# A change to a kernel

A Trainium2 kernel in raw Bass. Each change is traced through the code before it is run; then its result is given, and at the end why.

## The inputs

From the reference program:

~~~python
kernel_name = 'mk_adaln_d1_jaxref_r4_8d4f0b'
~~~

The reference program's inputs, by name, type and shape:

~~~text
L0_attn_x: float32 [8, 512, 256]
L0_attn_Wq: float32 [256, 256]
L0_attn_bq: float32 [256]
L0_attn_Wk: float32 [256, 256]
L0_attn_bk: float32 [256]
L0_attn_Wv: float32 [256, 256]
L0_attn_bv: float32 [256]
L0_attn_Wo: float32 [256, 256]
L0_attn_bo: float32 [256]
L0_ffn_weight: float32 [256, 256]
L0_ffn_bias: float32 [256]
L0_c: float32 [8, 256]
L0_wmod: float32 [256, 1536]
~~~

## The kernel

This version passes the check below. Parts that the changes do not touch are left out, as marked.

~~~python
from contextlib import ExitStack
import concourse.bass as bass
from concourse import mybir
ALU = mybir.AluOpType
ACT = mybir.ActivationFunctionType
F32 = mybir.dt.float32
F32R = mybir.dt.float32r
F8 = mybir.dt.float8e4
I32 = mybir.dt.int32
AX_X = mybir.AxisListType.X
P = 128
HEADS = 16
LN_EPS = 1e-5
BLOCK = 32
FP6_MAX = 7.5
MX_EPS = 1e-30
TO_E4M3 = 64.0
TIE_DOWN = -(2.0 ** -21) / TO_E4M3
def adaln_block(nc, x, wq, bq, wk, bk, wv, bv, wo, bo, wf, bf, cond, wmod, out):
    B, L, D = x.shape
    NT = L // P
    NC = D // P
    DH = D // HEADS
    HC = HEADS // NC
    INV_SCALE = 1.0 / float(DH) ** 0.5
    NB = D // BLOCK
    MODS = wmod.shape[1] // D
    assert P % DH == 0 and L == 512 and D == 256
    OFFS = [0]
    while 2 * max(OFFS[-1], 1) < L or OFFS[-1] == 0:
        OFFS.append(max(1, 2 * OFFS[-1]))
    NO = len(OFFS)
    assert NO == 10
    SLOT = [2 * (n % 4) + n // 4 for n in range(8)] + [8, 10]
    NS = 11
    REST = NS
    SLOTS = NS + 1
    SCOL = 192
    CHUNKS = SLOTS // 4
    QK_POOL = [3, 6, 7, 9]
    QK_DVE = [n for n in range(NO) if n not in QK_POOL]
    V_EARLY = 2
    V_AT, HT_AT, XDT_AT, FFN_AT, SUM_AT = [0, 0, 1, 2], 3, 7, [9, 9, 9, 10], [5, 6, 10]
    QK_AT = {0: [2], 1: [4], 2: [5], 3: [8]}
    QUANT_AT, DEQUANT_AT, RESULT_AT = 3, 5, 9
    PV_POOL = [0, 2, 4, 6, 8]
    PV_DVE = [n for n in range(NO) if n not in PV_POOL]
    ORDER = [0, 1, REST] + list(range(2, NO))
    SETS = [[0, 1, 2, 3], [4, 5, 6, 7], [8, 9]]
    GABO, GA, GB, GBBF, CB, SB = range(6)
    NROWS, NATT = 6, 2
    rows_dram = nc.dram_tensor("mod_rows", [B, NROWS, D], F32, kind="Internal")
    cols_dram = nc.dram_tensor("mod_cols", [B, P, 2 * NC], F32, kind="Internal")
    with ExitStack() as ctx:
        def sb(name, shape, dt=F32):
            return ctx.enter_context(nc.sbuf_tensor(name, shape, dt))
        def sem(name):
            return ctx.enter_context(nc.semaphore(name))
        ps01, ps23, ps45, ps67 = (ctx.enter_context(nc.psum_tensor(f"ps{i}", [P, 2, 512], F32)) for i in range(4))
        ident = sb("ident", [P, P])
# ... lines 61 to 102 left out
        stats2 = sb("stats2", [P, NT, 6])
# ... lines 104 to 122 left out
        x_res_b = sb("x_res_b", [P, NT, D])
        x1 = sb("x1", [P, NT, D])
        x1_b = sb("x1_b", [P, NT, D])
# ... lines 126 to 134 left out
        outb = sb("outb", [P, NT, D])
# ... lines 136 to 147 left out
        s_rowsa = sem("attention_rows_loaded")
        s_rowsf = sem("ffn_rows_loaded")
        s_xres = sem("x_res_loaded")
        s_out = sem("out_stored")
# ... lines 152 to 154 left out
        s_ln2 = sem("layer_norm2_dve_step")
# ... lines 156 to 181 left out
        s_acc0 = sem("acc_started")
        s_pv = sem("pv_product_done")
        s_pvadd = sem("pv_dve_step")
        s_pvpool = sem("pv_pool_added")
        s_o = sem("attention_out_ready")
        s_wog = sem("wo_gated")
        s_wfg = sem("wf_gated")
        s_xrb = sem("x_res_biased")
        s_yp = sem("y_in_psum")
        s_x1 = sem("x1_ready")
        s_x1b = sem("x1_biased")
        s_post = sem("post_dve_step")
        s_x1n = sem("x1_norm_ready")
        s_mod = sem("x1_norm_scaled")
        s_h2 = sem("h2_ready")
# ... lines 197 to 201 left out
        s_ffp = sem("ffn_in_psum")
        s_outb = sem("out_ready")
        CONST_SUM = 5 + 4 * NC
        CONST_BC = CONST_SUM + 3
        CONST_ALL = CONST_BC + NO - 1
        SETUP_COLS, SETUP_ROWS = 12, 19
        NLN1, NRS1, NLN2, NRS2 = 3, 2, 3, 2
        NPOST = 3
        NSM = 5
        TILE = [(t // 2, (t % 2) * D) for t in range(NT)]
        QK_N, QP_N, PV_N = len(QK_DVE), len(QK_POOL), NO
        PP_N, PD_N = len(PV_POOL), len(PV_DVE)
        def by_token(ps):
            return ps[:, :, :].rearrange("p k (t c) -> p (k t) c", c=D)
        def over(small, n):
            return small.unsqueeze(2).broadcast_to([small.shape[0], small.shape[1], n])
        def iterations(eng, step):
            step(-2, True, False, False, False)
            step(-1, True, True, False, False)
            step(0, True, True, True, False)
            step(1, True, True, True, True)
            with eng.Fori(2, B - 2) as b:
                step(b, True, True, True, True)
            step(B - 2, False, True, True, True)
            step(B - 1, False, False, True, True)
            step(B, False, False, False, True)
        def first(b):
            return isinstance(b, int) and b == 0
        block = ctx.enter_context(nc.Block())
        @block.sync
        def _(sp):
            sp.dma_start(cond_sb[:, :], cond).then_inc(s_small, 16)
            sp.dma_start(brow[:, 0, :], bo.partition_broadcast(B)).then_inc(s_small, 16)
            sp.dma_start(brow[:, 1, :], bf.partition_broadcast(B)).then_inc(s_small, 16)
            for i, v in enumerate((bq, bk, bv)):
                sp.dma_start(bias_rows[NC * i:NC * i + NC, :], v.rearrange("(c p) -> c p", p=P)).then_inc(s_small, 16)
            sp.dma_start(x_in[:, :, :], x[0].rearrange("(t p) c -> p t c", p=P)).then_inc(s_xin, 16)
            sp.dma_start(wmod_sb[:, :, :], wmod.rearrange("(k p) n -> p k n", p=P)).then_inc(s_wmod, 16)
            for i, v in enumerate((wq, wk, wv, wo, wf)):
                sp.dma_start(w_raw[:, i, :, :], v.rearrange("(c p) k -> p c k", p=P)).then_inc(s_wld, 16)
            sp.dma_start(x_res[:, :, :], x[0].rearrange("(t p) c -> p t c", p=P)).then_inc(s_xres, 16)
            sp.wait_ge(s_cset, SETUP_COLS)
            sp.dma_start(cols_dram.ap().rearrange("b p k -> p b k"), cols8[:, :, :]).then_inc(s_spill, 16)
            sp.wait_ge(s_cset, SETUP_ROWS)
            sp.dma_start(rows_dram.ap(), rows8[:, :, :]).then_inc(s_spill, 16)
            sp.wait_ge(s_spill, 32)
            sp.dma_start(cols[:, :], cols_dram.ap()[0]).then_inc(s_cols, 16)
            sp.dma_start(rows_att[:, :, :], rows_dram.ap()[0, 0:NATT].partition_broadcast(P)).then_inc(s_rowsa, 16)
            sp.dma_start(rows_ffn[:, :, :], rows_dram.ap()[0, NATT:].partition_broadcast(P)).then_inc(s_rowsf, 16)
            def loads(b):
                sp.wait_ge(s_xnorm, b)
                sp.dma_start(x_in[:, :, :], x[b].rearrange("(t p) c -> p t c", p=P)).then_inc(s_xin, 16)
            def col_loads(b):
                sp.wait_ge(s_hT, b)
                sp.dma_start(cols[:, :], cols_dram.ap()[b]).then_inc(s_cols, 16)
            def step(b, ahead, pre, post):
                if ahead:
                    loads(b + 3)
                if post:
                    sp.wait_ge(s_x1b, b)
                    sp.wait_ge(s_wfg, b)
                    sp.wait_ge(s_h2, b)
                    sp.dma_start(rows_ffn[:, :, :],
                                 rows_dram.ap()[b, NATT:].partition_broadcast(P)).then_inc(s_rowsf, 16)
                if ahead:
                    col_loads(b + 3)
                if post:
                    sp.wait_ge(s_outb, b)
                    sp.dma_start(out[b - 1].rearrange("(t p) c -> p t c", p=P), outb[:, :, :]).then_inc(s_out, 16)
                if pre:
                    sp.wait_ge(s_wog, b + 1)
                    sp.wait_ge(s_xrb, b + 1)
                    sp.dma_start(x_res[:, :, :], x[b + 1].rearrange("(t p) c -> p t c", p=P)).then_inc(s_xres, 16)
                    sp.dma_start(rows_att[:, :, :],
                                 rows_dram.ap()[b + 1, 0:NATT].partition_broadcast(P)).then_inc(s_rowsa, 16)
            for b in (1, 2):
                loads(b)
                col_loads(b)
            step(0, True, True, False)
            with sp.Fori(1, B - 3) as b:
                step(b, True, True, True)
            step(B - 3, False, True, True)
            step(B - 2, False, True, True)
            step(B - 1, False, False, True)
            sp.wait_ge(s_outb, B)
            sp.dma_start(out[B - 1].rearrange("(t p) c -> p t c", p=P), outb[:, :, :]).then_inc(s_out, 16)
            sp.wait_ge(s_out, 16 * B)
        @block.gpsimd
        def _(pool):
            nc.gpsimd.memset(ident[:, :], 0.0).then_inc(s_const, 1)
            pool.wait_ge(s_const, 1)
            nc.gpsimd.affine_select(out=ident[:, :], in_=ident[:, :], compare_op=ALU.not_equal, fill=1.0, base=0,
                                    pattern=[[-1, P]], channel_multiplier=1).then_inc(s_const, 1)
            nc.gpsimd.memset(tie[:, :], TIE_DOWN).then_inc(s_const, 1)
            nc.gpsimd.memset(minus_half[:, :], -0.5).then_inc(s_const, 1)
            nc.gpsimd.memset(sel_sum[:, :, :, :], 1.0).then_inc(s_const, 1)
            pool.wait_ge(s_const, 5)
            n = 5
            for half_ in range(2):
                for c in range(NC):
# ... lines 302 to 305 left out
                    n += 1
                    pool.wait_ge(s_const, n)
                    nc.gpsimd.affine_select(out=v, in_=v, compare_op=ALU.is_ge, fill=0.0, base=DH - 1 - DH * base,
                                            pattern=[[DH, 32]], channel_multiplier=-1).then_inc(s_const, 1)
# ... lines 310 to 312 left out
            for part in range(2):
                pool.wait_ge(s_const, CONST_SUM + 1 + part)
                v = sel_bc_f[:, :, :, :].rearrange("p s c (g k) -> p s (c g) k", k=DH)
                nc.gpsimd.affine_select(out=v, in_=v, compare_op=ALU.not_equal, fill=1.0, base=-16 * part,
                                        pattern=[[-32, 4], [-1, HEADS], [0, DH]],
                                        channel_multiplier=1).then_inc(s_const, 1)
            for n in range(1, NO):
                nc.gpsimd.memset(prod[:, n, :, 0:OFFS[n]], 0.0).then_inc(s_const, 1)
            def gate_projection(b):
                pool.wait_ge(s_rowsa, 16 * b + 16)
                if first(b):
                    pool.wait_ge(s_wTe, 5)
                else:
                    pool.wait_ge(s_yp, b)
                nc.gpsimd.tensor_tensor(wo_g[:, :, :], wT[:, 3, :, :],
                                        rows_att[:, GA:GA + 1, :].broadcast_to([P, NC, D]), ALU.mult).then_inc(s_wog, 1)
            def bias_x(b):
                pool.wait_ge(s_xres, 16 * b + 16)
                if not first(b):
                    pool.wait_ge(s_x1, b)
                nc.gpsimd.tensor_tensor(x_res_b[:, :, :], x_res[:, :, :],
                                        rows_att[:, GABO:GABO + 1, :].broadcast_to([P, NT, D]),
                                        ALU.add).then_inc(s_xrb, 1)
            def ffn_row(i):
                return rows_ffn[:, i - NATT:i - NATT + 1, :]
            def gate_ffn(b):
                if not first(b):
                    pool.wait_ge(s_ffp, b)
                nc.gpsimd.tensor_tensor(wf_g[:, :, :], wT[:, 4, :, :],
                                        ffn_row(GB).broadcast_to([P, NC, D]), ALU.mult).then_inc(s_wfg, 1)
            def rstd_before(b):
                pool.wait_ge(s_var1, b + 1)
                nc.gpsimd.tensor_tensor(rstd1[:, :], var1[:, :], minus_half[:, :], ALU.pow).then_inc(s_rs1, 1)
                pool.wait_ge(s_rs1, NRS1 * b + 1)
                nc.gpsimd.tensor_tensor(shift1[:, :], negmean1[:, :], rstd1[:, :], ALU.mult).then_inc(s_rs1, 1)
            def rstd_after(b):
                pool.wait_ge(s_var2, b + 1)
                nc.gpsimd.tensor_tensor(rstd2[:, :], var2[:, :], minus_half[:, :], ALU.pow).then_inc(s_rs2, 1)
                pool.wait_ge(s_rs2, NRS2 * b + 1)
                nc.gpsimd.tensor_tensor(shift2[:, :], negmean2[:, :], rstd2[:, :], ALU.mult).then_inc(s_rs2, 1)
            def qk_product(b, n):
                o = OFFS[n]
                if n == QK_POOL[0]:
                    pool.wait_ge(s_qk, 2 * NC * (b + 1))
                    if not first(b):
                        pool.wait_ge(s_sp, b)
                nc.gpsimd.tensor_tensor(prod[:, n, :, o:L], qT[:, :, o:L], kT[:, :, 0:L - o],
                                        ALU.mult).then_inc(s_prodp, 1)
            def bias_x1(b):
                pool.wait_ge(s_rowsf, 16 * b + 16)
                pool.wait_ge(s_x1, b + 1)
                nc.gpsimd.tensor_tensor(x1_b[:, :, :], x1[:, :, :], ffn_row(GBBF).broadcast_to([P, NT, D]),
                                        ALU.add).then_inc(s_x1b, 1)
            def modulate(b):
                pool.wait_ge(s_x1n, b + 1)
                nc.gpsimd.tensor_tensor(x1_norm[:, :, :], x1_norm[:, :, :], ffn_row(CB).broadcast_to([P, NT, D]),
                                        ALU.mult).then_inc(s_mod, 1)
                pool.wait_ge(s_mod, b + 1)
                nc.gpsimd.tensor_tensor(h2[:, :, :], x1_norm[:, :, :], ffn_row(SB).broadcast_to([P, NT, D]),
                                        ALU.add).then_inc(s_h2, 1)
            def pv_add(b, j):
                n = PV_POOL[j + 1]
                o = OFFS[n]
                pool.wait_ge(s_pv, PV_N * b + n + 1)
                if j:
                    pool.wait_ge(s_pvpool, (PP_N - 1) * b + j)
                nc.gpsimd.tensor_tensor(acc_pool[:, :, o:L], acc_pool[:, :, o:L], pv_pool[:, j % 2, :, o:L],
                                        ALU.add).then_inc(s_pvpool, 1)
            def step(b, norm, pre, main, post):
                if norm:
                    rstd_before(b + 2)
                if pre:
                    for n in QK_POOL[:-1]:
                        qk_product(b + 1, n)
                if post:
                    rstd_after(b - 1)
                    bias_x1(b - 1)
                    modulate(b - 1)
                    gate_ffn(b - 1)
                if main:
                    pv_add(b, 0)
                if pre:
                    qk_product(b + 1, QK_POOL[-1])
                if main:
                    pv_add(b, 1)
                    gate_projection(b)
                    pv_add(b, 2)
                    pv_add(b, 3)
                    bias_x(b)
            iterations(pool, step)
        @block.tensor
        def _(pe):
            pe.wait_ge(s_const, 3)
            pe.wait_ge(s_cset, 3)
            for k in range(NC):
                mm = nc.tensor.transpose(ps23[:, 0, B * k:B * k + B], silu[:, P * k:P * k + P], ident[0:B, 0:B])
            mm.then_inc(s_pset, 1)
            pe.wait_ge(s_aset, 2)
            pe.wait_ge(s_wmod, 16)
            for j, dst in enumerate((ps45[0:B, 0, :], ps45[0:B, 1, :], ps67[0:B, 0, :])):
                for k in range(NC):
                    mm = nc.tensor.matmul(dst, siluT[:, k, :], wmod_sb[:, k, 512 * j:512 * j + 512],
                                          start=(k == 0), stop=(k == NC - 1))
            mm.then_inc(s_pset, 1)
            pe.wait_ge(s_cset, 5)
            for j in range(2 * NC):
# ... lines 419 to 421 left out
            mm = nc.tensor.transpose(ps23[:, 1, 64:64 + 3 * NC], bias_rows[:, :], ident[0:3 * NC, 0:3 * NC])
            mm.then_inc(s_pset, 1)
            pe.wait_ge(s_wld, 80)
            for i in range(5):
# ... lines 426 to 432 left out
                for k in range(NC):
                    for c in range(NC):
                        mm = nc.tensor.transpose(ps[:, k, P * c:P * c + P], w_raw[:, i, c, P * k:P * k + P],
                                                 ident[:, :])
                mm.then_inc(s_pset, 1)
            def h_transposes(b):
                pe.wait_ge(s_xnorm, b + 1)
                if first(b):
                    pe.wait_ge(s_wTe, 5)
                else:
                    pe.wait_ge(s_vn, b)
                for t in range(NT):
                    for c in range(NC):
                        mm = nc.tensor.transpose(ps01[:, c, P * t:P * t + P], x_norm[:, t, P * c:P * c + P],
                                                 ident[:, :])
                mm.then_inc(s_hTp, 1)
            def qk(b, j):
                if j == 0:
# ... lines 451 to 459 left out
                for k in range(NC):
                    mm = nc.tensor.matmul(ps[:, j % NC, :], wT[:, j // NC, k, P * (j % NC):P * (j % NC) + P],
                                          hT[:, k, :], start=(k == 0), stop=(k == NC - 1))
                mm.then_inc(s_qkp, 1)
            def v_piece(b, piece):
                j, k = piece // NC, piece % NC
                if piece == 0:
                    pe.wait_ge(s_qk, 2 * NC * b + NC)
                mm = nc.tensor.matmul(ps01[:, j, :], wT[:, 2, k, P * j:P * j + P], hT[:, k, :],
                                      start=(k == 0), stop=(k == NC - 1))
                if piece == NC * NC - 1:
                    mm.then_inc(s_vp, 1)
            def head_sums(b, which, norm):
                pe.wait_ge(s_prod, QK_N * b + sum(n <= max(SETS[which]) for n in QK_DVE))
                pe.wait_ge(s_prodp, QP_N * b + sum(n <= max(SETS[which]) for n in QK_POOL))
                if which == 0:
                    if first(b):
# ... lines 477 to 487 left out
                if which == 2:
                    mm.then_inc(s_sp, 1)
            def scores_by_token(b, post):
                pe.wait_ge(s_s, 2 * b + 2)
                if post:
                    pe.wait_ge(s_outb, b - 1)
                for t in range(NT):
                    col = SCOL * (t % 2)
                    nc.tensor.transpose(ps23[:, t // 2, col:col + P], s_sb[:, P * t:P * t + P], ident[:, :])
                    mm = nc.tensor.transpose(ps23[:, t // 2, col + P:col + SCOL], s2_sb[:, P * t:P * t + P],
                                             ident[0:64, 0:64])
                mm.then_inc(s_T, 1)
            def weight_rows(b, post):
                pe.wait_ge(s_lo, b + 1)
                if post:
                    pe.wait_ge(s_x1, b)
                for j in range(CHUNKS):
                    dst = (ps45[:, 0, :], ps45[:, 1, :], ps67[:, 0, :])[j]
                    for t in range(NT):
                        mm = nc.tensor.transpose(
                            dst[:, P * t:P * t + P],
                            w_split[:, t, 4 * j:4 * j + 4, :, :].bitcast(F32).rearrange("p s a h -> p (s a h)"),
                            ident[:, :])
                    mm.then_inc(s_wrp, 1)
            def broadcast(b, k):
                s = REST if ORDER[k] == REST else SLOT[ORDER[k]]
                ps = (ps45, ps67)[k % 2]
                if k == 0 and first(b):
                    pe.wait_ge(s_selbc, 1)
                if k == 2 or k == 3:
                    pe.wait_ge(s_pv, PV_N * b + k - 1)
                if k == 4:
                    pe.wait_ge(s_acc0, b + 1)
                if k >= 5:
                    pe.wait_ge(s_pv, PV_N * b + k - 2)
                pe.wait_ge(s_wr, CHUNKS * b + max(s // 4 + 1, min(k + 2, CHUNKS)))
                for c in range(NC):
                    mm = nc.tensor.matmul(ps[:, c, :], sel_bc[:, s % 4, c, :], w_rows[:, s // 4, :],
                                          start=True, stop=True)
                mm.then_inc(s_bc, 1)
            def project(b):
                pe.wait_ge(s_o, b + 1)
                pe.wait_ge(s_wog, b + 1)
                for t, (k2, col) in enumerate(TILE):
                    for k in range(NC):
                        mm = nc.tensor.matmul(ps67[:, k2, col:col + D], acc[:, k, P * t:P * t + P], wo_g[:, k, :],
                                              start=(k == 0), stop=(k == NC - 1))
                mm.then_inc(s_yp, 1)
            def xd_transposes(b, pre):
                pe.wait_ge(s_xd, b + 1)
                if pre:
                    pe.wait_ge(s_qk, 2 * NC * (b + 3))
                for t in range(NT):
                    for c in range(NC):
                        mm = nc.tensor.transpose(ps23[:, c, P * t:P * t + P], xd[:, t, P * c:P * c + P], ident[:, :])
                mm.then_inc(s_xdTp, 1)
            def ffn(b, t):
                if t == 0:
                    pe.wait_ge(s_xdT, b + 1)
                    pe.wait_ge(s_wfg, b + 1)
                k2, col = TILE[t]
                for k in range(NC):
                    mm = nc.tensor.matmul(ps23[:, k2, col:col + D], xdT[:, k, P * t:P * t + P], wf_g[:, k, :],
                                          start=(k == 0), stop=(k == NC - 1))
                if t == NT - 1:
                    mm.then_inc(s_ffp, 1)
            def step(b, norm, pre, main, post):
                if pre:
                    for j in range(2 * NC):
                        qk(b + 1, j)
                if post:
                    project(b - 1)
                if pre:
                    for i in range(V_EARLY):
                        v_piece(b + 1, i)
                if main:
                    weight_rows(b, post)
                fill = [[] for _ in ORDER]
                if pre:
                    for i in range(V_EARLY, NC * NC):
                        fill[V_AT[i]] += [lambda i=i: v_piece(b + 1, i)]
                if norm:
                    fill[HT_AT] += [lambda: h_transposes(b + 2)]
                if post:
                    fill[XDT_AT] += [lambda: xd_transposes(b - 1, pre)]
                    for t in range(NT):
                        fill[FFN_AT[t]] += [lambda t=t: ffn(b - 1, t)]
                if pre:
                    for i in range(3):
                        fill[SUM_AT[i]] += [lambda i=i: head_sums(b + 1, i, norm)]
                    fill[NO] += [lambda: scores_by_token(b + 1, post)]
                for k in range(len(ORDER)):
                    if main:
                        broadcast(b, k)
                    for f in fill[k]:
                        f()
            iterations(pe, step)
        def evacuate_qk(act, b, j):
            act.wait_ge(s_qkp, 2 * NC * b + j + 1)
            if j == 0 and first(b):
                act.wait_ge(s_cset, SETUP_COLS)
            nc.scalar.activation((qT, kT)[j // NC][:, j % NC, :], (ps01, ps23)[j // NC][:, j % NC, :], ACT.Identity,
                                 bias=bias_cols[:, j:j + 1]).then_inc(s_qk, 1)
        def evacuate_v(act, b):
            if not first(b):
                act.wait_ge(s_acc0, b)
            act.wait_ge(s_vp, b + 1)
            for c in range(NC):
                ins = nc.scalar.activation(v_next[:, c, :], ps01[:, c, :], ACT.Identity,
                                           bias=bias_cols[:, 2 * NC + c:2 * NC + c + 1],
                                           accum_out=v_sum[:, c:c + 1])
            ins.then_inc(s_vn, 1)
        @block.scalar
        def _(act):
# ... lines 602 to 604 left out
            nc.scalar.activation(siluT[:, :, :], ps23[:, 0, 0:NC * B].rearrange("p (k b) -> p k b", b=B),
                                 ACT.Copy).then_inc(s_aset, 1)
            for i in range(5):
                act.wait_ge(s_pset, 4 + i)
                ps = (ps01, ps67)[i % 2]
                nc.scalar.activation(wT[:, i, :, :], ps[:, :, 0:D], ACT.Copy).then_inc(s_wTe, 1)
                if i == 0:
                    act.wait_ge(s_const, CONST_BC)
                    nc.scalar.activation(sel_bc[:, :, :, :], sel_bc_f[:, :, :, :], ACT.Copy).then_inc(s_selbc, 1)
            def norm(src, dst, rstd, shift, done):
                for t in range(NT):
                    ins = nc.scalar.activation(dst[:, t, :], src[:, t, :], ACT.Identity,
                                               scale=rstd[:, t:t + 1], bias=shift[:, t:t + 1])
                ins.then_inc(done, 1)
            def statistics_before(b):
                act.wait_ge(s_xin, 16 * b + 16)
                if not first(b):
                    act.wait_ge(s_hTp, b)
                for t in range(NT):
                    ins = nc.scalar.activation(x_norm[:, t, :], x_in[:, t, :], ACT.Identity,
                                               accum_out=sum1[:, t:t + 1])
                ins.then_inc(s_ln1, 1)
                act.wait_ge(s_ln1, NLN1 * b + 1)
                nc.scalar.activation(negmean1[:, :], sum1[:, :], ACT.Copy, scale=-1.0 / D).then_inc(s_ln1, 1)
                act.wait_ge(s_ln1, NLN1 * b + 2)
                for t in range(NT):
                    ins = nc.scalar.activation(x_norm[:, t, :], x_in[:, t, :], ACT.Square, bias=negmean1[:, t:t + 1],
                                               accum_out=sq1[:, t:t + 1])
                ins.then_inc(s_ln1, 1)
                act.wait_ge(s_ln1, NLN1 * b + 3)
                nc.scalar.activation(var1[:, :], sq1[:, :], ACT.Copy, scale=1.0 / D, bias=LN_EPS).then_inc(s_var1, 1)
            def norm_before(b):
                act.wait_ge(s_rs1, NRS1 * (b + 1))
                norm(x_in, x_norm, rstd1, shift1, s_xnorm)
            def norm_after(b):
                act.wait_ge(s_rs2, NRS2 * (b + 1))
                if not first(b):
                    act.wait_ge(s_h2, b)
                norm(x1, x1_norm, rstd2, shift2, s_x1n)
            def h_modulated(b):
                act.wait_ge(s_hTp, b + 1)
                act.wait_ge(s_cols, 16 * b + 16)
                if not first(b):
                    act.wait_ge(s_vp, b)
                for c in range(NC):
                    ins = nc.scalar.activation(hT[:, c, :], ps01[:, c, :], ACT.Identity,
                                               scale=cols[:, NC + c:NC + c + 1], bias=cols[:, c:c + 1])
                ins.then_inc(s_hT, 1)
            def step(b, norm, pre, main, post):
                if norm:
                    statistics_before(b + 2)
                if main:
                    act.wait_ge(s_sp, b + 1)
                    nc.scalar.activation(s_sb[:, :], ps01[:, 0, :], ACT.Copy).then_inc(s_s, 1)
                    nc.scalar.activation(s2_sb[:, :], ps01[0:64, 1, :], ACT.Copy).then_inc(s_s, 1)
                    act.wait_ge(s_vn, b + 1)
                    if not first(b):
                        act.wait_ge(s_pv, PV_N * b)
                    nc.scalar.activation(vT[:, :, :], v_next[:, :, :], ACT.Copy).then_inc(s_v, 1)
                    act.wait_ge(s_max, b + 1)
                    nc.scalar.activation(em[:, :, :], mx0[:, :, :], ACT.Exp, scale=-INV_SCALE).then_inc(s_em, 1)
                    act.wait_ge(s_d, b + 1)
                    nc.scalar.activation(e[:, :, :, :], d[:, :, :, :], ACT.Exp, scale=INV_SCALE).then_inc(s_e, 1)
                if pre:
                    for j in range(2 * NC):
                        evacuate_qk(act, b + 1, j)
                if main:
                    act.wait_ge(s_w, b + 1)
                    nc.scalar.activation(w_split[:, :, :, 0, :], w[:, :, :, :], ACT.Copy).then_inc(s_hi, 1)
                if norm:
                    norm_before(b + 2)
                if main:
                    for j in range(CHUNKS):
                        act.wait_ge(s_wrp, CHUNKS * b + j + 1)
                        src = (ps45[:, 0, :], ps45[:, 1, :], ps67[:, 0, :])[j]
                        nc.scalar.activation(w_rows[:, j, :], src, ACT.Copy).then_inc(s_wr, 1)
                if post:
                    norm_after(b - 1)
                if main:
                    act.wait_ge(s_bc, (NO + 1) * b + ORDER.index(REST) + 1)
                    for c in range(NC):
                        ins = nc.scalar.activation(acc[:, c, :], ps45[:, c, :], ACT.Copy, scale=v_sum[:, c:c + 1])
                    ins.then_inc(s_acc0, 1)
                if pre:
                    evacuate_v(act, b + 1)
                if norm:
                    h_modulated(b + 2)
                if post:
                    act.wait_ge(s_const, 3)
                    act.wait_ge(s_z, b)
                    nc.scalar.activation(q8[:, :], zq[:, :], ACT.Identity, bias=tie[:, 0:1],
                                         saturate=False).then_inc(s_q8, 1)
                    act.wait_ge(s_xdTp, b)
                    for c in range(NC):
                        ins = nc.scalar.activation(xdT[:, c, :], ps23[:, c, :], ACT.Copy)
                    ins.then_inc(s_xdT, 1)
            iterations(act, step)
        @block.vector
        def _(dve):
            def chain(s, per, b):
                k = [0]
                def link(ins):
                    k[0] += 1
                    ins.then_inc(s, 1)
                    dve.wait_ge(s, per * b + k[0])
                return link, k
            link, k = chain(s_cset, 0, 0)
            dve.wait_ge(s_aset, 1)
# ... lines 713 to 737 left out
            for i, m in enumerate((2, 5)):
                nc.vector.tensor_scalar(sgn[:, i, :], mod[:, m, :], 0.0, 2.0, ALU.is_ge, ALU.mult)
                link(nc.vector.tensor_scalar(mag[:, i, :], mod[:, m, :], -1.0, None, ALU.mult))
                link(nc.vector.scalar_tensor_tensor(out=mag[:, i, :], in0=mod[:, m, :], scalar=0.25,
                                                    in1=mag[:, i, :], op0=ALU.max, op1=ALU.max))
            nc.vector.tensor_scalar(rows8[:, CB, :], mod[:, 4, :], 1.0, None, ALU.add)
            link(nc.vector.tensor_copy(rows8[:, SB, :], mod[:, 3, :]))
            link(nc.vector.scalar_tensor_tensor(out=rows8[:, GA:GB + 1, :], in0=sgn[:, :, :], scalar=-1.0,
                                                in1=mag[:, :, :], op0=ALU.add, op1=ALU.mult))
            link(nc.vector.tensor_tensor(rows8[:, GABO:GBBF + 1:GBBF - GABO, :], rows8[:, GA:GB + 1, :], brow[:, :, :], ALU.mult))
            assert k[0] == SETUP_ROWS
            def variance_after(b):
                link, k = chain(s_ln2, NLN2, b)
                dve.wait_ge(s_x1, b + 1)
                for t in range(NT):
                    nc.vector.bn_stats(stats2[:, t, :], x1[:, t, :])
                link(nc.vector.engine_nop())
                nc.vector.tensor_tensor(mean2[:, :], stats2[:, :, 1], stats2[:, :, 4], ALU.add)
                nc.vector.tensor_tensor(diff2[:, :], stats2[:, :, 1], stats2[:, :, 4], ALU.subtract)
                link(nc.vector.tensor_tensor(var2[:, :], stats2[:, :, 2], stats2[:, :, 5], ALU.add))
                nc.vector.tensor_scalar(negmean2[:, :], mean2[:, :], -0.5, None, ALU.mult)
                nc.vector.tensor_scalar(var2[:, :], var2[:, :], 1.0 / D, LN_EPS, ALU.mult, ALU.add)
                link(nc.vector.scalar_tensor_tensor(out=diff2[:, :], in0=diff2[:, :], scalar=0.25, in1=diff2[:, :],
                                                    op0=ALU.mult, op1=ALU.mult))
                nc.vector.tensor_tensor(var2[:, :], var2[:, :], diff2[:, :], ALU.add).then_inc(s_var2, 1)
                assert k[0] == NLN2
            def qk_product(b, n):
                if n == QK_DVE[0]:
                    dve.wait_ge(s_qk, 2 * NC * (b + 1))
                    if not first(b):
                        dve.wait_ge(s_sp, b)
                o = OFFS[n]
                nc.vector.tensor_tensor(prod[:, n, :, o:L], qT[:, :, o:L], kT[:, :, 0:L - o],
                                        ALU.mult).then_inc(s_prod, 1)
            def residual(b):
                dve.wait_ge(s_yp, b + 1)
                dve.wait_ge(s_xrb, b + 1)
                if not first(b):
                    dve.wait_ge(s_x1b, b)
                nc.vector.tensor_tensor(x1[:, :, :], by_token(ps67), x_res_b[:, :, :], ALU.add).then_inc(s_x1, 1)
            def block_maxima(b):
                dve.wait_ge(s_h2, b + 1)
                nc.vector.tensor_reduce(amax[:, :], h2[:, :, :].rearrange("p t (g k) -> p (t g) k", k=BLOCK), AX_X,
                                        ALU.max, apply_absolute_value=True).then_inc(s_post, 1)
            def quantise(b):
                link, k = chain(s_post, NPOST, b)
                k[0] = 1
                dve.wait_ge(s_post, NPOST * b + 1)
                link(nc.vector.tensor_scalar(mx_scale[:, :], amax[:, :], TO_E4M3 / FP6_MAX, TO_E4M3 * MX_EPS,
                                             ALU.mult, ALU.max))
                link(nc.vector.reciprocal(mx_inv[:, :], mx_scale[:, :]))
                assert k[0] == NPOST
                if not first(b):
                    dve.wait_ge(s_xdTp, b)
                nc.vector.tensor_tensor(zq[:, :].rearrange("p (g k) -> p g k", k=BLOCK),
                                        h2[:, :, :].rearrange("p t (g k) -> p (t g) k", k=BLOCK),
                                        over(mx_inv[:, :], BLOCK), ALU.mult).then_inc(s_z, 1)
            def dequantise(b):
                dve.wait_ge(s_const, 1)
                dve.wait_ge(s_q8, b + 1)
                nc.vector.tensor_tensor(xd[:, :, :].rearrange("p t (g k) -> p (t g) k", k=BLOCK),
                                        q8[:, :].rearrange("p (g k) -> p g k", k=BLOCK),
                                        over(mx_scale[:, :], BLOCK), ALU.mult).then_inc(s_xd, 1)
            def result(b):
                dve.wait_ge(s_ffp, b + 1)
                dve.wait_ge(s_x1b, b + 1)
                if not first(b):
                    dve.wait_ge(s_out, 16 * b)
                nc.vector.tensor_tensor(outb[:, :, :], by_token(ps23), x1_b[:, :, :], ALU.add).then_inc(s_outb, 1)
            def scores_view(k2, order):
                v = ps23[:, k2, 0:2 * SCOL].rearrange("p (t s h) -> p t s h", t=2, h=HEADS)[:, :, 0:NS, :]
                return v.rearrange(f"p t s h -> {order}")
            def softmax_max(b):
                link, k = chain(s_sm, NSM, b)
                dve.wait_ge(s_T, b + 1)
                for k2 in range(2):
                    ins = nc.vector.tensor_reduce(mx[:, 2 * k2:2 * k2 + 2, :], scores_view(k2, "p t h s"), AX_X,
                                                  ALU.max)
                link(ins)
                nc.vector.tensor_scalar(mx0[:, :, :], mx[:, :, :], 0.0, None, ALU.max).then_inc(s_max, 1)
                dve.wait_ge(s_max, b + 1)
                for k2 in range(2):
                    ins = nc.vector.tensor_tensor(
                        d[:, 2 * k2:2 * k2 + 2, :, :], scores_view(k2, "p t s h"),
                        mx0[:, 2 * k2:2 * k2 + 2, :].unsqueeze(2).broadcast_to([P, 2, NS, HEADS]), ALU.subtract)
                ins.then_inc(s_d, 1)
            def per_head(v, n):
                return v[:, :, :].unsqueeze(2).broadcast_to([P, NT, n, HEADS])
            def softmax_weights(b):
                link, k = chain(s_sm, NSM, b)
                k[0] = 1
                dve.wait_ge(s_em, b + 1)
                dve.wait_ge(s_e, b + 1)
                link(nc.vector.tensor_tensor(w[:, :, 0:NS, :], e[:, :, :, :], per_head(em, NS), ALU.subtract))
                link(nc.vector.tensor_reduce(z_sum[:, :, :], w[:, :, 0:NS, :].rearrange("p t s h -> p t h s"), AX_X,
                                             ALU.add))
                link(nc.vector.scalar_tensor_tensor(out=z_all[:, :, :], in0=em[:, :, :], scalar=float(L),
                                                    in1=z_sum[:, :, :], op0=ALU.mult, op1=ALU.add))
                link(nc.vector.reciprocal(z_inv[:, :, :], z_all[:, :, :]))
                nc.vector.tensor_tensor(w[:, :, REST, :], em[:, :, :], z_inv[:, :, :], ALU.mult)
                nc.vector.tensor_tensor(w[:, :, 0:NS, :], w[:, :, 0:NS, :], per_head(z_inv, NS),
                                        ALU.mult).then_inc(s_w, 1)
                assert k[0] == NSM
            def softmax_low(b):
                dve.wait_ge(s_hi, b + 1)
                nc.vector.tensor_tensor(w_split[:, :, :, 1, :], w[:, :, :, :],
                                        w_split[:, :, :, 0, :].bitcast(F32), ALU.subtract).then_inc(s_lo, 1)
            def pv(b, between):
                link, k = chain(s_pvadd, PD_N, b)
                jp = 0
                for n in range(NO):
                    o = OFFS[n]
                    k_pos = ORDER.index(n)
                    ps = (ps45, ps67)[k_pos % 2]
                    dve.wait_ge(s_bc, (NO + 1) * b + k_pos + 1)
                    if n == 0:
                        dve.wait_ge(s_v, b + 1)
                        dst = acc_pool
                        if not first(b):
                            dve.wait_ge(s_o, b)
                    elif n in PV_POOL:
                        dst = pv_pool[:, jp % 2]
                        if jp >= 2:
                            dve.wait_ge(s_pvpool, (PP_N - 1) * b + jp - 1)
                        jp += 1
                    else:
                        dst = pv_dve
                    dst = dst[:, :, :]
                    nc.vector.tensor_tensor(dst[:, :, o:L], ps[:, :, o:L], vT[:, :, 0:L - o],
                                            ALU.mult).then_inc(s_pv, 1)
                    between(n)
                    if n in PV_DVE:
                        if n == PV_DVE[0]:
                            dve.wait_ge(s_acc0, b + 1)
                        dve.wait_ge(s_pv, PV_N * b + n + 1)
                        link(nc.vector.tensor_tensor(acc[:, :, o:L], acc[:, :, o:L], pv_dve[:, :, o:L], ALU.add))
                dve.wait_ge(s_pvpool, (PP_N - 1) * (b + 1))
                nc.vector.tensor_tensor(acc[:, :, :], acc[:, :, :], acc_pool[:, :, :], ALU.add).then_inc(s_o, 1)
            def step(b, norm, pre, main, post):
                def between(n):
                    if pre:
                        for m in QK_AT.get(n, []):
                            qk_product(b + 1, m)
                    if post and n == QUANT_AT:
                        block_maxima(b - 1)
                        quantise(b - 1)
                    if post and n == DEQUANT_AT:
                        dequantise(b - 1)
                    if post and n == RESULT_AT:
                        result(b - 1)
                if main:
                    softmax_max(b)
                    softmax_weights(b)
                if pre:
                    qk_product(b + 1, QK_DVE[0])
                if main:
                    softmax_low(b)
                if pre:
                    qk_product(b + 1, QK_DVE[1])
                if post:
                    residual(b - 1)
                    variance_after(b - 1)
                if main:
                    pv(b, between)
                else:
                    for n in range(NO):
                        between(n)
            iterations(dve, step)
_INS = ["L0_attn_x", "L0_attn_Wq", "L0_attn_bq", "L0_attn_Wk", "L0_attn_bk", "L0_attn_Wv", "L0_attn_bv", "L0_attn_Wo",
        "L0_attn_bo", "L0_ffn_weight", "L0_ffn_bias", "L0_c", "L0_wmod"]
def kernel(**inputs):
# ... lines 909 to 913 left out
    for name in _INS:
        a = np.ascontiguousarray(inputs[name])
        arrays[f"in_{name}"] = a
        args.append(nc.dram_tensor(f"in_{name}", a.shape, mybir.dt.from_np(a.dtype), kind="ExternalInput").ap())
    out = nc.dram_tensor("out_x", arrays["in_L0_attn_x"].shape, F32, kind="ExternalOutput").ap()
# ... lines 919 to 922 left out
~~~

## The check

Each version is built for the chip and then run in the instruction-level simulator with its race detector on. The run must end, and the outputs must be finite and agree with the reference within bounds. A version can fail by a data race, a semaphore race, a deadlock, NaN or inf, wrong values, a read of memory that it has not written, or a refusal by the build. The simulator fills memory that was never written with NaN and refuses most reads of bytes that still belong to an earlier tile. The race detector takes semaphore waits and drains, with what follows from them, as order. Queue order serves between TensorE's matmuls and transposes, except in the row-tile case below; on another engine it does not order a compute instruction's write after an earlier compute instruction's read, whatever the distance. It also counts as data races, when nothing orders them, two engines on one PSUM bank and 32-partition quadrant, reads included; two matmuls from different row tiles of one tiling mode into one bank and quadrant; and two Pool instructions in which different Q7 cores both read or both write the same 16 partitions, the cores being counted from each operand's start partition. A wait on an engine's compute instruction covers its earlier compute instructions. Most reads of SBUF or PSUM bytes last written under another tensor's name are refused, padding included.

## Change 1, to the kernel above

~~~diff
--- before.py
+++ after.py
@@ -42,7 +42,7 @@
     V_EARLY = 2
     V_AT, HT_AT, XDT_AT, FFN_AT, SUM_AT = [0, 0, 1, 2], 3, 7, [9, 9, 9, 10], [5, 6, 10]
     QK_AT = {0: [2], 1: [4], 2: [5], 3: [8]}
-    QUANT_AT, DEQUANT_AT, RESULT_AT = 3, 5, 9
+    QUANT_AT, DEQUANT_AT = 3, 5
     PV_POOL = [0, 2, 4, 6, 8]
     PV_DVE = [n for n in range(NO) if n not in PV_POOL]
     ORDER = [0, 1, REST] + list(range(2, NO))
@@ -187,7 +187,8 @@
         s_wog = sem("wo_gated")
         s_wfg = sem("wf_gated")
         s_xrb = sem("x_res_biased")
-        s_yp = sem("y_in_psum")
+        s_xrp = sem("x_res_in_psum")
+        s_yp = sem("x1_in_psum")
         s_x1 = sem("x1_ready")
         s_x1b = sem("x1_biased")
         s_post = sem("post_dve_step")
@@ -319,7 +320,6 @@
             for n in range(1, NO):
                 nc.gpsimd.memset(prod[:, n, :, 0:OFFS[n]], 0.0).then_inc(s_const, 1)
             def gate_projection(b):
-                pool.wait_ge(s_rowsa, 16 * b + 16)
                 if first(b):
                     pool.wait_ge(s_wTe, 5)
                 else:
@@ -327,9 +327,10 @@
                 nc.gpsimd.tensor_tensor(wo_g[:, :, :], wT[:, 3, :, :],
                                         rows_att[:, GA:GA + 1, :].broadcast_to([P, NC, D]), ALU.mult).then_inc(s_wog, 1)
             def bias_x(b):
+                pool.wait_ge(s_rowsa, 16 * b + 16)
                 pool.wait_ge(s_xres, 16 * b + 16)
                 if not first(b):
-                    pool.wait_ge(s_x1, b)
+                    pool.wait_ge(s_xrp, b)
                 nc.gpsimd.tensor_tensor(x_res_b[:, :, :], x_res[:, :, :],
                                         rows_att[:, GABO:GABO + 1, :].broadcast_to([P, NT, D]),
                                         ALU.add).then_inc(s_xrb, 1)
@@ -379,10 +380,15 @@
                 nc.gpsimd.tensor_tensor(acc_pool[:, :, o:L], acc_pool[:, :, o:L], pv_pool[:, j % 2, :, o:L],
                                         ALU.add).then_inc(s_pvpool, 1)
             def step(b, norm, pre, main, post):
+                if main:
+                    bias_x(b)
+                if pre:
+                    for n in QK_POOL[:1]:
+                        qk_product(b + 1, n)
                 if norm:
                     rstd_before(b + 2)
                 if pre:
-                    for n in QK_POOL[:-1]:
+                    for n in QK_POOL[1:-1]:
                         qk_product(b + 1, n)
                 if post:
                     rstd_after(b - 1)
@@ -398,7 +404,6 @@
                     gate_projection(b)
                     pv_add(b, 2)
                     pv_add(b, 3)
-                    bias_x(b)
             iterations(pool, step)
         @block.tensor
         def _(pe):
@@ -499,9 +504,9 @@
                 mm.then_inc(s_T, 1)
             def weight_rows(b, post):
                 pe.wait_ge(s_lo, b + 1)
-                if post:
-                    pe.wait_ge(s_x1, b)
                 for j in range(CHUNKS):
+                    if j == 2 and post:
+                        pe.wait_ge(s_x1, b)
                     dst = (ps45[:, 0, :], ps45[:, 1, :], ps67[:, 0, :])[j]
                     for t in range(NT):
                         mm = nc.tensor.transpose(
@@ -525,13 +530,23 @@
                     mm = nc.tensor.matmul(ps[:, c, :], sel_bc[:, s % 4, c, :], w_rows[:, s // 4, :],
                                           start=True, stop=True)
                 mm.then_inc(s_bc, 1)
+            def add_rows(ps, rows_in):
+                for k2 in range(2):
+                    mm = nc.tensor.matmul(ps[:, k2, :].rearrange("p (t c) -> p t c", c=D), ident[:, :],
+                                          rows_in[:, 2 * k2:2 * k2 + 2, :], start=True, stop=False,
+                                          skip_group_check=True)
+                return mm
+            def residual(b):
+                pe.wait_ge(s_xrb, b + 1)
+                pe.wait_ge(s_pv, PV_N * b + ORDER[NO - 1] + 1)
+                add_rows(ps67, x_res_b).then_inc(s_xrp, 1)
             def project(b):
                 pe.wait_ge(s_o, b + 1)
                 pe.wait_ge(s_wog, b + 1)
                 for t, (k2, col) in enumerate(TILE):
                     for k in range(NC):
                         mm = nc.tensor.matmul(ps67[:, k2, col:col + D], acc[:, k, P * t:P * t + P], wo_g[:, k, :],
-                                              start=(k == 0), stop=(k == NC - 1))
+                                              start=False, stop=(k == NC - 1), skip_group_check=True)
                 mm.then_inc(s_yp, 1)
             def xd_transposes(b, pre):
                 pe.wait_ge(s_xd, b + 1)
@@ -545,10 +560,12 @@
                 if t == 0:
                     pe.wait_ge(s_xdT, b + 1)
                     pe.wait_ge(s_wfg, b + 1)
+                    pe.wait_ge(s_x1b, b + 1)
+                    add_rows(ps23, x1_b)
                 k2, col = TILE[t]
                 for k in range(NC):
                     mm = nc.tensor.matmul(ps23[:, k2, col:col + D], xdT[:, k, P * t:P * t + P], wf_g[:, k, :],
-                                          start=(k == 0), stop=(k == NC - 1))
+                                          start=False, stop=(k == NC - 1), skip_group_check=True)
                 if t == NT - 1:
                     mm.then_inc(s_ffp, 1)
             def step(b, norm, pre, main, post):
@@ -581,6 +598,8 @@
                         broadcast(b, k)
                     for f in fill[k]:
                         f()
+                if main:
+                    residual(b)
             iterations(pe, step)
         def evacuate_qk(act, b, j):
             act.wait_ge(s_qkp, 2 * NC * b + j + 1)
@@ -636,7 +655,18 @@
             def norm_before(b):
                 act.wait_ge(s_rs1, NRS1 * (b + 1))
                 norm(x_in, x_norm, rstd1, shift1, s_xnorm)
+            def evacuate_x1(b):
+                act.wait_ge(s_yp, b + 1)
+                if not first(b):
+                    act.wait_ge(s_x1b, b)
+                nc.scalar.activation(x1[:, :, :], by_token(ps67), ACT.Copy).then_inc(s_x1, 1)
+            def result(b):
+                act.wait_ge(s_ffp, b + 1)
+                if not first(b):
+                    act.wait_ge(s_out, 16 * b)
+                nc.scalar.activation(outb[:, :, :], by_token(ps23), ACT.Copy).then_inc(s_outb, 1)
             def norm_after(b):
+                act.wait_ge(s_x1, b + 1)
                 act.wait_ge(s_rs2, NRS2 * (b + 1))
                 if not first(b):
                     act.wait_ge(s_h2, b)
@@ -651,8 +681,6 @@
                                                scale=cols[:, NC + c:NC + c + 1], bias=cols[:, c:c + 1])
                 ins.then_inc(s_hT, 1)
             def step(b, norm, pre, main, post):
-                if norm:
-                    statistics_before(b + 2)
                 if main:
                     act.wait_ge(s_sp, b + 1)
                     nc.scalar.activation(s_sb[:, :], ps01[:, 0, :], ACT.Copy).then_inc(s_s, 1)
@@ -671,8 +699,10 @@
                 if main:
                     act.wait_ge(s_w, b + 1)
                     nc.scalar.activation(w_split[:, :, :, 0, :], w[:, :, :, :], ACT.Copy).then_inc(s_hi, 1)
+                if post:
+                    evacuate_x1(b - 1)
                 if norm:
-                    norm_before(b + 2)
+                    statistics_before(b + 2)
                 if main:
                     for j in range(CHUNKS):
                         act.wait_ge(s_wrp, CHUNKS * b + j + 1)
@@ -688,6 +718,7 @@
                 if pre:
                     evacuate_v(act, b + 1)
                 if norm:
+                    norm_before(b + 2)
                     h_modulated(b + 2)
                 if post:
                     act.wait_ge(s_const, 3)
@@ -698,6 +729,7 @@
                     for c in range(NC):
                         ins = nc.scalar.activation(xdT[:, c, :], ps23[:, c, :], ACT.Copy)
                     ins.then_inc(s_xdT, 1)
+                    result(b - 1)
             iterations(act, step)
         @block.vector
         def _(dve):
@@ -769,12 +801,6 @@
                 o = OFFS[n]
                 nc.vector.tensor_tensor(prod[:, n, :, o:L], qT[:, :, o:L], kT[:, :, 0:L - o],
                                         ALU.mult).then_inc(s_prod, 1)
-            def residual(b):
-                dve.wait_ge(s_yp, b + 1)
-                dve.wait_ge(s_xrb, b + 1)
-                if not first(b):
-                    dve.wait_ge(s_x1b, b)
-                nc.vector.tensor_tensor(x1[:, :, :], by_token(ps67), x_res_b[:, :, :], ALU.add).then_inc(s_x1, 1)
             def block_maxima(b):
                 dve.wait_ge(s_h2, b + 1)
                 nc.vector.tensor_reduce(amax[:, :], h2[:, :, :].rearrange("p t (g k) -> p (t g) k", k=BLOCK), AX_X,
@@ -798,12 +824,6 @@
                 nc.vector.tensor_tensor(xd[:, :, :].rearrange("p t (g k) -> p (t g) k", k=BLOCK),
                                         q8[:, :].rearrange("p (g k) -> p g k", k=BLOCK),
                                         over(mx_scale[:, :], BLOCK), ALU.mult).then_inc(s_xd, 1)
-            def result(b):
-                dve.wait_ge(s_ffp, b + 1)
-                dve.wait_ge(s_x1b, b + 1)
-                if not first(b):
-                    dve.wait_ge(s_out, 16 * b)
-                nc.vector.tensor_tensor(outb[:, :, :], by_token(ps23), x1_b[:, :, :], ALU.add).then_inc(s_outb, 1)
             def scores_view(k2, order):
                 v = ps23[:, k2, 0:2 * SCOL].rearrange("p (t s h) -> p t s h", t=2, h=HEADS)[:, :, 0:NS, :]
                 return v.rearrange(f"p t s h -> {order}")
@@ -883,8 +903,6 @@
                         quantise(b - 1)
                     if post and n == DEQUANT_AT:
                         dequantise(b - 1)
-                    if post and n == RESULT_AT:
-                        result(b - 1)
                 if main:
                     softmax_max(b)
                     softmax_weights(b)
@@ -895,7 +913,6 @@
                 if pre:
                     qk_product(b + 1, QK_DVE[1])
                 if post:
-                    residual(b - 1)
                     variance_after(b - 1)
                 if main:
                     pv(b, between)
~~~

### Trace

1. The hunks in order:
- `RESULT_AT` dropped; semaphore `s_xrp` added.
- Pool: the `s_rowsa` wait moves from `gate_projection` to `bias_x`, which waits `s_xrp` instead of `s_x1` and opens the step; product 3 precedes `rstd_before`.
- PE: the `s_x1` wait in `weight_rows` moves to `j == 2`; `add_rows` seeds `ps67` from `x_res_b` and `ps23` from `x1_b`; `project` and `ffn` use `start=False`; `residual(b)` ends the step.
- ACT: `evacuate_x1` (`ps67` to `x1`) and `result` (`ps23` to `outb`) added; `norm_after` waits `s_x1`; `statistics_before` and `norm_before` move later.
- DVE: `residual` and `result` removed, with waits on `s_yp`, `s_xrb`, `s_x1b`, `s_ffp`, `s_out`.

2. Operands. `ident`, `x_res_b` and `x1_b` are F32 in SBUF. `rows_in[:, 2*k2:2*k2+2, :]` is 2 × 256 = 512 columns. The output `ps[:, k2, :]` is 512 fp32, exactly one 2 KiB bank. The Trainium skill page "TensorE: Matmul & The Clock Gate" allows a 128×512 moving operand for all dtypes. ACT may read PSUM and write SBUF. On `skip_group_check` the Trainium skill does not say.

3. Accumulation. Does `start=False` add onto the seed? By the Trainium skill page "PSUM — Partial Sum Buffer", a starting matmul clears the bits of its bank and sets those it writes, and a second start in that bank would break the sum. `add_rows` writes all 512 columns of both banks on 128 partitions.
- `ps67`: between `residual(b)` and `project(b)` PE runs only `qk`, which `evacuate_qk` reads from `ps01` and `ps23`.
- `ps23`: `FFN_AT = [9, 9, 9, 10]`, so only `broadcast(b, 10)` intervenes, into `ps45`. `head_sums` comes after `ffn` in `fill[10]`.
- Layout: `TILE[t] = (t // 2, (t % 2) * 256)` matches `"p (t c)"` with tokens `2*k2 + t`.

The sums equal those of the removed DVE adds.

4. Can `residual(b)` overwrite `ps67` under a DVE read? `ORDER = [0,1,11,2,3,4,5,6,7,8,9]`. Odd positions use `ps67`; the last is 9, with `ORDER[9] = 8`. The wait is `s_pv >= 10b + 9`, reached by product n = 8 (b = 0: 9; b = 5: 59). Product 9 reads `ps45`. ACT's read of `ps67[:, 0]` for `w_rows` was covered at `broadcast` k = 1 by `s_wr >= 3b + 3`. The overwrite is ordered.

5. `evacuate_x1(b-1)` reads both `ps67` banks after `s_yp >= b`. The next writer is `weight_rows` j = 2, behind `s_x1 >= b`. Chunks 0 and 1 now write `ps45` without that wait. DVE's last read there, product 9 of b−1, precedes `softmax_low(b)`, so `s_lo >= b + 1` covers it. ACT's `acc` read of `ps45` was covered by `s_acc0` at k = 4.

6. `x1`. Does ACT's write race with readers of the previous batch?
- Pool `bias_x1(b-1)`: `s_x1b >= b`.
- DVE `bn_stats`: `s_yp >= b+1` follows `project(b)`, which waits `s_o >= b+1`, a later DVE instruction.
- ACT `norm_after(b-1)`, on the same engine, so a semaphore is needed: `s_x1n`, then Pool `modulate`, `s_h2`, DVE `block_maxima(b-1)` inside `pv(b)`, `s_o`, `s_yp`. For b = B−1, step B−1 has both main and post, so the chain holds there too.

New reads: `norm_after`, `variance_after` and `bias_x1` each wait `s_x1 >= b+1`.

7. `x_res_b`, `x1_b`, `rows_att`.
- `residual(b)` waits `s_xrb >= b+1`; the rewrite waits `s_xrp >= b`.
- `ffn` waits `s_x1b >= b+1`. Is the rewrite in `bias_x1(b)` ordered after PE's read for b−1? It waits `s_x1 >= b+1`. That increment is issued on ACT in step b+1, after `result(b-1)` waited `s_ffp >= b` in step b. The chain orders it.
- `gate_projection(b)` follows `bias_x(b)` in the same Pool step, hence after `s_rowsa >= 16b + 16`. SP reloads only after `s_wog` and `s_xrb` reach b+1.

8. `ps23` and `outb`. The seed follows `s_xdT >= b+1`, the end of ACT's `xdT` reads. `result` waits `s_ffp` and `s_out >= 16b`. `scores_by_token(b+1)` waits `s_outb >= b`, now raised by ACT with the same count. In steps B−1 and B that call is absent: `xd_transposes(B-1)` waits `s_xd >= B`, which follows `s_q8 >= B`, an ACT instruction later than `result(B-2)`. That wait covers the earlier read; step B−1 closes the same way one batch lower.

9. What leaned on the removed DVE waits?
- `acc`: ACT rewrites it after `evacuate_x1(b-1)` waited `s_yp >= b`, and DVE adds wait `s_acc0`.
- `xd`, `zq`: `quantise` keeps `s_xdTp >= b`.
- `var2`, `negmean2`: the earlier `s_h2` wait covers Pool's reads.
- `xdT`: ACT waited `s_ffp` in the previous `result`.

Each has its own guard.

10. Moved norms. `statistics_before(b+2)` writes `x_norm` after `s_hTp >= b+2`. It writes `negmean1` and `var1` after the previous `norm_before` waited `s_rs1`. `norm_before` rewrites `x_norm` behind `s_rs1`, which follows `s_var1`. Pool rewrites `rstd1` after `s_var1`, a later ACT instruction than the last read. The `s_sb` copies that now open the step wait `s_sp >= b+1`, which PE raises after `scores_by_token(b-1)`.

11. Is there a cycle?
- PE `fill[3]` waits `s_xnorm >= b+3`. Before `norm_before`, ACT needs `s_bc` at k = 2 and `s_vp` from `fill[2]`, both earlier on PE.
- `s_rs1` needs Pool past `bias_x(b)` and product 3. Product 3 needs `s_qk`, raised earlier in ACT's step.
- `bias_x(b)` needs `s_xrp >= b`: `residual(b-1)` sits behind `scores_by_token(b)`, which needs `s_s >= 2b + 2`, ACT's first two copies of step b, gated by `s_sp` alone.
- It also needs SP step b−1: `s_xnorm` and `s_hT >= b+2`, `s_x1b`, `s_wfg`, `s_h2` and `s_outb >= b−1`, `s_wog` and `s_xrb >= b`, all raised in engine step b−1.
- b = 0 uses the prologue loads. b = 1 needs `s_xnorm >= 3` and `s_hT >= 3` from step 0. b = B−1 is loaded in SP step B−2, where `pre` is true.
- Steps −2 and −1: statistics, `rstd_before`, `norm_before`, `h_transposes`, `h_modulated` form a straight chain.
- ACT `result(b-1)` waits `s_ffp` from `fill[10]`, which precedes `scores_by_token` in that list.

Every wait points backwards. Each changed semaphore has one incrementing engine, once per batch; `s_outb` ends at B.

12. The waits inside `head_sums` and `qk`, and parts of `kernel`, are left out; the verdict rests on the printed lines.

13. Weighing: no race, cycle or wrong sum follows from the printed lines. The riskiest new access is the seed into `ps67`, closed by `pe.wait_ge(s_pv, PV_N * b + ORDER[NO - 1] + 1)`; next is ACT's write of `x1`, closed through `s_yp`. What remains is the treatment of the seeded groups and the unprinted waits. The version is expected to pass.

Verdict before the run: it passes the check (chance of passing: 77 in 100).

### Result

The version passed the check.

## Why change 1 passed

A near version failed with a data race:

~~~text
PsumBankConflict: PSUM bank conflict (core 0): Activation READ(ps3) and the earlier DVE READ(ps3) both use PSUM bank 6, partitions 0-31, and nothing orders them: the earlier instruction is DVE instruction #80 and engine Activation is only synchronized with DVE instructions through #75.
Prior Instruction I-1967 : DVE BNStats out=[dt.float32@stats2_set+6:[[24, 128], [1, 6]]] in=[dt.float32@ps3_set+256:[[1024, 128], [1, 256]]] 
Current Instruction I-1513 : ACT Activation wait:S[x1_in_psum]>=1 out=[dt.float32@x1_set:[[1024, 128], [1, 1024]]] in=[dt.float32@ps3_set:[[1024, 128], [1, 1024]], 0, 1, 0] func=ActivationFunctionType.Copy  update:S[x1_ready]++1
~~~

From that version to this one:

~~~diff
--- before.py
+++ after.py
@@ -508,5 +508,4 @@
                     if j == 2 and post:
                         pe.wait_ge(s_x1, b)
-                        pe.wait_ge(s_ln2, NLN2 * (b - 1) + 1)
                     dst = (ps45[:, 0, :], ps45[:, 1, :], ps67[:, 0, :])[j]
                     for t in range(NT):
@@ -782,7 +781,7 @@
             def variance_after(b):
                 link, k = chain(s_ln2, NLN2, b)
-                dve.wait_ge(s_yp, b + 1)
+                dve.wait_ge(s_x1, b + 1)
                 for t in range(NT):
-                    nc.vector.bn_stats(stats2[:, t, :], by_token(ps67)[:, t, :])
+                    nc.vector.bn_stats(stats2[:, t, :], x1[:, t, :])
                 link(nc.vector.engine_nop())
                 nc.vector.tensor_tensor(mean2[:, :], stats2[:, :, 1], stats2[:, :, 4], ALU.add)
~~~

The exposed place is `ps67` after `project`. The change adds a ScalarE reader, `evacuate_x1`, gated by `s_yp`. The check counts two engines on one PSUM bank and quadrant as a race, reads included. The Trainium skill page "PSUM — Partial Sum Buffer" agrees: a ScalarE read overlapping a VectorE read raised the collision error on trn2.

The near version let DVE start on the same signal, `dve.wait_ge(s_yp, b + 1)`, with `bn_stats` reading `by_token(ps67)[:, t, :]`. The message names that pair. I-1967 reads `ps3_set+256`, token tile 1 in bank 6. I-1513, the `x1` copy, waits only on `x1_in_psum`, which PE raises; ACT was synchronized with DVE only through #75, while the read was #80.

Here `variance_after` keeps `dve.wait_ge(s_x1, b + 1)` and reads `x1[:, t, :]` in SBUF, so ACT alone reads the projected sum. DVE's earlier reads of `ps67`, ending with product 8, are ordered before ACT through `residual`'s wait on `s_pv >= 10b + 9`, then `project` and `s_yp`. The next write waits `s_x1 >= b` at `j == 2`. In the original kernel DVE's `residual` was the only reader at that point.

The seeded sums hold because `add_rows` starts each whole bank once and no other start reaches that bank before the `start=False` matmuls. Behaviour on a chip: not run.

The trace in hindsight. Steps 3 to 6 decided it: one start per seeded bank, `ORDER[9] = 8` giving `s_pv >= 10b + 9`, and step 6's note that `variance_after` waits `s_x1 >= b+1`. Step 5 tested only the next writer of `ps67` and did not ask about a second reading engine, which is what failed in the near version. Step 3 inferred the targets of `qk` from `evacuate_qk`, its own lines being left out; steps 8 and 11 did not include the unprinted waits of `qk` and `head_sums`. The result settles, for the simulator, that those waits suffice and that the seeded groups with `skip_group_check=True` are accepted.

To carry over. When a PSUM evacuation moves to another engine, list every engine that touches that bank between the matmul's semaphore and the next write, readers included. Two readers on different engines released by the same matmul semaphore are not ordered with each other; where both would read one PSUM bank and quadrant, one must wait on the other or read the SBUF copy.
